# A change to a kernel

A Trainium2 kernel in Tile for eight cores. Each change is traced through the code before it is run; then its result is given, and at the end why.

## The inputs

From the reference program:

~~~python
kernel_name = 'mk_seq_preln_d1_jaxref_r8_ea6a46'
_drawn_inputs = setup_float32
def setup_float32(seed: int=0):
    np.random.seed(seed)
    _w = jnp.asarray
    def _L0_attn_setup():
        import jax, jax.numpy as jnp
        import numpy as np
        NQ, NKV, HD, SW = (32, 8, 64, 64)
        QM = NQ // NKV
        def _rope_tables(L):
            inv_freq = (1.0 / 1024.0) ** jnp.linspace(0.0, 1.0, HD // 4)
            inv_freq = jnp.concatenate([inv_freq, jnp.zeros(HD // 4)])
            theta = jnp.arange(L, dtype=jnp.float32)[:, None] * inv_freq[None, :]
            return (jnp.cos(theta), jnp.sin(theta))
        def _apply_rope(x, cos, sin):
            x1, x2 = jnp.split(x, 2, axis=-1)
            return jnp.concatenate([x1 * cos + x2 * sin, -x1 * sin + x2 * cos], axis=-1)
        key = jax.random.key(0)
        k1, k2, k3 = jax.random.split(key, 3)
        B, L, D = (1, 256, 256)
        x = jax.random.normal(k1, (B, L, D), jnp.float32)
        W_qkv = jax.random.normal(k2, (D, (NQ + 2 * NKV) * HD), jnp.float32) * 0.02
        W_out = jax.random.normal(k3, (NQ * HD, D), jnp.float32) * 0.02
        s = jnp.zeros((1, NKV, QM), jnp.float32)
        return {'x': x, 'W_qkv': W_qkv, 'W_out': W_out, 's': s}
    _L0_attn_in = _L0_attn_setup()
    def _L0_ffn_setup():
        import math
        import jax, jax.numpy as jnp
        import numpy as np
        NUM_EXPERTS = 8
        TOP_K = 2
        CAP_FACTOR = 1.25
        D_MODEL = 256
        D_HIDDEN = 1024
        B, S = (4, 256)
        key = jax.random.key(0)
        ks = jax.random.split(key, 6)
        x = jax.random.normal(ks[0], (B, S, D_MODEL), dtype=jnp.float32)
        gating_w = jax.random.normal(ks[1], (D_MODEL, NUM_EXPERTS), dtype=jnp.float32) * (1.0 / math.sqrt(D_MODEL))
        w1 = jax.random.normal(ks[2], (NUM_EXPERTS, D_MODEL, D_HIDDEN), dtype=jnp.float32) * (1.0 / math.sqrt(D_MODEL))
        b1 = jnp.zeros((NUM_EXPERTS, D_HIDDEN), dtype=jnp.float32)
        w2 = jax.random.normal(ks[3], (NUM_EXPERTS, D_HIDDEN, D_MODEL), dtype=jnp.float32) * (1.0 / math.sqrt(D_HIDDEN))
        b2 = jnp.zeros((NUM_EXPERTS, D_MODEL), dtype=jnp.float32)
        return {'x': x, 'gating_w': gating_w, 'w1': w1, 'b1': b1, 'w2': w2, 'b2': b2}
    _L0_ffn_in = _L0_ffn_setup()
    _d = {'L0_attn_x': _L0_attn_in['x'], 'L0_attn_W_qkv': _L0_attn_in['W_qkv'], 'L0_attn_W_out': _L0_attn_in['W_out'], 'L0_attn_s': _L0_attn_in['s'], 'L0_ffn_gating_w': _L0_ffn_in['gating_w'], 'L0_ffn_w1': _L0_ffn_in['w1'], 'L0_ffn_b1': _L0_ffn_in['b1'], 'L0_ffn_w2': _L0_ffn_in['w2'], 'L0_ffn_b2': _L0_ffn_in['b2']}
    _x0 = _d['L0_attn_x']
    _d['L0_attn_x'] = jax.random.normal(jax.random.fold_in(jax.random.key(0), 1), (4, 512, 256), dtype=_x0.dtype)
    del _x0
    return _d
def setup_float32(seed=0):
    import zlib
    import numpy as np
    out = dict(_drawn_inputs(seed))
    spreads = {'L0_attn_s': (0.0, 0.1), 'L0_ffn_b1': (0.0, 0.1), 'L0_ffn_b2': (0.0, 0.1)}
    factors = {}
    for name, (base, spread) in spreads.items():
        noise = np.random.default_rng([zlib.crc32(name.encode()), seed]).standard_normal(out[name].shape)
        drawn = base * np.exp(spread * noise) if base else spread * noise
        out[name] = jnp.asarray(drawn.astype(out[name].dtype))
    for name, factor in factors.items():
        out[name] = (out[name] * factor).astype(out[name].dtype)
    return out
def setup_inputs():
    return {k: jnp.asarray(v).astype(jnp.bfloat16) for k, v in setup_float32(0).items()}
~~~

## The kernel

This version passes the check below. Parts that the changes do not touch are left out, as marked.

~~~python
from contextlib import ExitStack
import numpy as np
import ml_dtypes
import concourse.tile as tile
import concourse.bass as bass
from concourse import mybir
from concourse.libnrt import PhysicalAddress, get_dma_mask_from_physical, logical_to_physical_core_id
F32 = mybir.dt.float32
BF16 = mybir.dt.bfloat16
I32 = mybir.dt.int32
U32 = mybir.dt.uint32
ALU = mybir.AluOpType
ACT = mybir.ActivationFunctionType
AX = mybir.AxisListType
GROUPS = [list(range(8))]
S = 96
SU = 16
SI = S // SU
CAP = 640.0
H = SI // 2
def input_shard_spec():
    return {"L0_attn_x": (("core_a", "core_b"), "hbm", None)}
def _shared_consts():
    p = np.arange(128)
    ident = np.eye(128)
    tri = (p[:, None] < p[None, :]).astype(np.float64)
    ones = np.ones((128, 128))
    trim = tri - 256.0 * ident
    i8 = np.broadcast_to(np.arange(8), (128, 8))
    q = np.arange(256)
    m0 = 1.0 - ((q[None, :] >= p[:, None]) & (q[None, :] < p[:, None] + 64))
    iota = np.broadcast_to(np.repeat(np.arange(S) - 256.0, 8), (128, S * 8))
    return np.concatenate([ident, trim, ones, m0, i8, iota], axis=1).astype(ml_dtypes.bfloat16)
def _core_consts():
# ... lines 35 to 43 left out
        mask = np.ones((128, 64), np.float32)
# ... lines 45 to 50 left out
    return out
def bc(ap, dim, n):
    a = ap.unsqueeze(dim)
    shape = list(a.shape)
    shape[dim] = n
    return a.to_broadcast(shape)
def kernel(tc: tile.TileContext, ins: dict, outs: list) -> None:
# ... lines 58 to 63 left out
    V, A, G, PE = nc.vector, nc.scalar, nc.gpsimd, nc.tensor
    sconst = nc.inline_tensor(_shared_consts(), name="sconst")
    cconst = nc.inline_tensor(_core_consts(), name="cconst")
    with ExitStack() as es:
        const = es.enter_context(tc.tile_pool(name="const", bufs=1))
        big = es.enter_context(tc.tile_pool(name="big", bufs=1))
        work = es.enter_context(tc.tile_pool(name="work", bufs=2))
        small = es.enter_context(tc.tile_pool(name="small", bufs=2))
        PS = bass.MemoryType.PSUM
        ps_o = es.enter_context(tc.tile_pool(name="ps_o", bufs=2, space=PS))
        ps_m = es.enter_context(tc.tile_pool(name="ps_m", bufs=2, space=PS))
        scores = es.enter_context(ExitStack())
        ps_s = scores.enter_context(tc.tile_pool(name="ps_s", bufs=2, space=PS))
        A.preload_act_table_set("natural_log_exp_and_others")
        xt = big.tile([128, 2, 256], BF16, name="xt")
        nc.sync.dma_start(out=xt[:], in_=x_flat.rearrange("(t p) d -> p t d", p=128))
        cst = const.tile([128, 648], BF16, name="cst")
        nc.scalar.dma_start(out=cst[:], in_=sconst[:, 0:648])
        ident, trim, ones, m0 = (cst[:, 0:128], cst[:, 128:256], cst[:, 256:384], cst[:, 384:640])
        i8 = cst[:, 640:648]
        wq = big.tile([128, 2, 3072], BF16, name="wq")
# ... lines 85 to 88 left out
        cc_t = const.tile([128, 200], F32, name="cc_t")
# ... lines 90 to 92 left out
        wo = big.tile([128, 16, 256], BF16, name="wo")
        sink = const.tile([128, 32], BF16, name="sink")
        nc.scalar.dma_start(out=sink[:], in_=s_in.rearrange("o g m -> (o g m)").unsqueeze(0).to_broadcast([128, 32]))
        gwb = const.tile([128, 2, 8], BF16, name="gwb")
        nc.scalar.dma_start(out=gwb[:], in_=gw.rearrange("(k p) e -> p k e", p=128))
        w1s = big.tile([128, 2, 1024], BF16, name="w1s")
        w2s = big.tile([128, 8, 256], BF16, name="w2s")
        b1b = const.tile([128, 8], BF16, name="b1b")
        b2b = const.tile([128, 256], BF16, name="b2b")
        iota = const.tile([128, S * 8], BF16, name="iota")
        def late_loads():
            for t in (wo[:, 0, 0:1], w1s[:, 0, 0:1], w2s[:, 0, 0:1], iota[:, 0:1], b1b[:, 0:1], b2b[:, 0:1]):
                G.tensor_copy(t, vf[:, 0, 0, 0:1])
            nc.sync.dma_start(out=wo[:], in_=wout.rearrange("(b p) n -> p b n", p=128))
            nc.sync.dma_start(out=iota[:], in_=sconst[:, 648:648 + S * 8])
            nc.sync.dma_start(out=w1s[:], in_=w1[bass.ds(pid, 1), :, :].rearrange("o (k p) h -> p (o k) h", p=128))
            nc.sync.dma_start(out=w2s[:], in_=w2[bass.ds(pid, 1), :, :].rearrange("o (k p) h -> p (o k) h", p=128))
            nc.sync.dma_start(out=b1b[:], in_=b1[bass.ds(pid, 1), :].rearrange("o (k p) -> p (o k)", p=128))
            nc.sync.dma_start(out=b2b[:], in_=b2[bass.ds(pid, 1), :].to_broadcast([128, 256]))
            G.tensor_copy(b1f[:], b1b[:])
        epsc = const.tile([128, 1], F32, name="epsc")
        G.memset(epsc[:], 1e-5)
        warm = const.tile([128, 512], BF16, name="warm")
        G.memset(warm[:], 0.0)
        def rstd_of(mv, n, name, r=None):
            if r is None:
                r = small.tile([128, n], F32, name="rs" + name)
            ln = small.tile([128, n], F32, name="ln" + name)
            A.activation(ln[:], mv[:, :, 1], ACT.Ln, bias=epsc[:])
            A.activation(r[:], ln[:], ACT.Exp, scale=-0.5)
            return r
        def stats(src, mv):
            st = small.tile([128, 6], F32, name="bnst", bufs=4)
            V.bn_stats(st[:], src)
            V.bn_aggr(mv, st[:])
        qTa = big.tile([128, 4, 4, 256], BF16, name="qTa")
        qT = [qTa[:, j, :, :] for j in range(4)]
        kTo, kTf = (big.tile([128, 4, 256], BF16, name="kT" + n) for n in "of")
        vo, vf = (big.tile([128, 2, 8, 65], BF16, name="v" + n) for n in "of")
        aT = big.tile([128, 16, 256], BF16, name="aT")
        xnT = big.tile([128, 2, 256], BF16, name="xnT")
        G.memset(vo[:, :, :, 64:65], 1.0)
        def k_tile(kt):
            return (kTo, kTf)[kt // 2][:, :, (kt % 2) * 128:(kt % 2 + 1) * 128]
        def v_tile(kt):
            return (vo, vf)[kt // 2][:, kt % 2, :, :]
        den_all = big.tile([128, 8, 2, 4], F32, name="den_all")
        esink = const.tile([128, 32], F32, name="esink")
        m3 = const.tile([128, 64], BF16, name="m3")
        cs_v = cc_t[:, 0:128].rearrange("p (t c f j) -> p t c f j", t=2, c=2, f=2)
        def ln_tiles(ts, name):
            mv = small.tile([128, len(ts), 2], F32, name="mv" + name)
            for i, t in enumerate(ts):
                stats(xt[:, t, :], mv[:, i, :])
            r = rstd_of(mv, len(ts), name)
            xn = [work.tile([128, 256], BF16, name="xn") for t in ts]
            for i, t in enumerate(ts):
                V.tensor_scalar(xn[i][:], xt[:, t, :], mv[:, i, 0:1], r[:, i:i + 1], ALU.subtract, ALU.mult)
            return xn
        def ln_transpose(xn):
            for t in range(2):
                pt = ps_m.tile([128, 2, 128], BF16, name="pt", tag="m")
                for k in range(2):
                    PE.transpose(pt[:, k, :], xn[t][:, k * 128:(k + 1) * 128], ident)
                (A.copy if t == 0 else V.tensor_copy)(xnT[:, :, t * 128:(t + 1) * 128], pt[:])
        def project(pp, t, w):
            for k in range(2):
                PE.matmul(pp, lhsT=xnT[:, k, t * 128:(t + 1) * 128], rhs=w(k), start=(k == 0), stop=(k == 1))
        def q_cols(j, mp):
            return lambda k: wq[:, k, j * 512:(j + 1) * 512].rearrange("p (g m d) -> p m g d", g=2, m=4)[:, 2 * mp:2 * mp + 2, :, :]
        def rope(pp, nh, name, pass_eng, evac=None):
            r = work.tile([128, 2, nh * 64], BF16, name="r" + name)
            t1 = work.tile([128, 2, nh, 2, 16], BF16, name="t1" + name)
            t2 = work.tile([128, 2, nh, 2, 16], BF16, name="t2" + name)
            view = lambda ap: ap.rearrange("p t (h f r j) -> p t h f r j", h=nh, f=2, r=2, j=16)
            v16 = lambda ap: ap.rearrange("p t (g r j) -> p t g r j", r=2, j=16)
            if evac is not None:
                evac(r[:], pp)
                src = r[:]
            else:
                src = pp
            v, rv = view(src), view(r[:])
            cs, sn = cs_v[:, :, 0, :, :], cs_v[:, :, 1, :, :]
            V.tensor_tensor(t1[:], v[:, :, :, :, 0, :], bc(cs, 2, nh), ALU.mult)
            for f in range(2):
                V.tensor_tensor(t2[:, :, :, f, :], v[:, :, :, 1 - f, 0, :], bc(sn[:, :, f, :], 2, nh), ALU.mult)
            if evac is None:
                for pe_, ts in pass_eng:
                    pe_(v16(r[:])[:, ts, :, 1, :], v16(src)[:, ts, :, 1, :])
            V.tensor_tensor(rv[:, :, :, :, 0, :], t1[:], t2[:], ALU.add)
            return r
        def each_t(f):
            return [(f, 0), (f, 1)]
        def both_t(f):
            return [(f, slice(0, 2))]
        def heads_T(pt, r, nb):
            for b in range(nb):
                for t in range(2):
                    PE.transpose(pt[:, b, t, :], r[:, t, b * 128:(b + 1) * 128], ident)
        def do_v(t, copy):
            pp = ps_o.tile([128, 512], F32, name="pv", tag="o")
            project(pp[:], t, lambda k: wq[:, k, 2560:3072])
            copy(vo[:, t, :, 0:64], pp[:].rearrange("p (h d) -> p h d", h=8))
        def q_proj(j, mp, pass_eng):
            pp = ps_m.tile([128, 2, 256], F32, name="pp", tag="m")
            for t in range(2):
                project(pp[:, t, :], t, q_cols(j, mp))
            return rope(pp[:], 4, "q", pass_eng)
        def q_trans(j, mp, r):
            pt = ps_m.tile([128, 2, 2, 128], BF16, name="ptq", tag="m")
            heads_T(pt, r, 2)
            V.tensor_copy(qTa[:, j, 2 * mp:2 * mp + 2, :], pt[:].rearrange("p m t c -> p m (t c)"))
        def score(j, mp, kt, eng=None):
            sc = ps_s.tile([128, 2, 2, 256], F32, name="sc", tag="sc")
            for g in range(2):
                PE.matmul(sc[:, g, :, :], lhsT=k_tile(kt)[g * 64:(g + 1) * 64, j, :],
                          rhs=qT[j][g * 64:(g + 1) * 64, 2 * mp:2 * mp + 2, :], start=True, stop=True)
            pe = work.tile([128, 4, 256], BF16, name="pe%d" % kt)
            A.activation(pe[:], sc[:].rearrange("p a b q -> p (a b) q"), ACT.Exp, scale=0.125)
            if kt == 0:
                (eng or G).tensor_tensor(pe[:, :, 0:192], pe[:, :, 0:192], bc(m0[:, 0:192], 1, 4), ALU.mult)
            elif kt == 1:
                (eng or G).tensor_tensor(pe[:, :, 128:256], pe[:, :, 128:256], bc(m0[:, 0:128], 1, 4), ALU.mult)
            elif kt == 3:
                (eng or G).tensor_tensor(pe[:, :, 0:64], pe[:, :, 0:64], bc(m3[:], 1, 4), ALU.mult)
            return pe
        acc = big.tile([128, 2, 256], F32, name="acc")
        class Av:
            def __init__(self, n, j, mp, P):
                self.n, self.j, self.mp, self.P, self.at = n, j, mp, P, [None, None]
            def av(self, qt):
                j, mp, P = self.j, self.mp, self.P
                o = ps_o.tile([128, 4, 65], F32, name="o", tag="o")
                for g in range(2):
                    for mm in range(2):
                        for kt in range(4):
                            PE.matmul(o[:, g * 2 + mm, :], lhsT=P[kt][:, g * 2 + mm, qt * 128:(qt + 1) * 128],
                                      rhs=v_tile(kt)[:, 2 * j + g, :], start=(kt == 0), stop=(kt == 3))
                den = den_all[:, self.n, qt, :]
                es_v = esink[:].rearrange("p (j g m) -> p j g m", j=4, g=2)[:, j, :, 2 * mp:2 * mp + 2]
                V.tensor_tensor(den.rearrange("p (g m) -> p g m", g=2),
                                o[:, :, 64].rearrange("p (g m) -> p g m", g=2), es_v, ALU.add)
                rd = small.tile([128, 4], F32, name="rd")
                V.reciprocal(rd[:], den)
                self.at[qt] = at = work.tile([128, 4, 64], BF16, name="at", bufs=4)
                V.tensor_tensor(at[:], o[:, :, 0:64], bc(rd[:], 2, 64), ALU.mult)
            def tr(self, qts=(0, 1), copy=None):
                n = len(qts)
                pa = ps_m.tile([128, 2, n, 128], BF16, name="pa", tag="m")
                for i, qt in enumerate(qts):
                    for g in range(2):
                        PE.transpose(pa[:, g, i, :], self.at[qt][:, 2 * g:2 * g + 2, :].rearrange("p a d -> p (a d)"), ident)
                dst = aT[:].rearrange("p (j g m) q -> p j g m q", j=4, g=2)[:, self.j, :, self.mp, qts[0] * 128:(qts[-1] + 1) * 128]
                (copy or V.tensor_copy)(dst, pa[:].rearrange("p g q c -> p g (q c)"))
        def outproj(blocks, first, qts=(0, 1)):
            y = ps_m.tile([128, 2, 256], F32, name="y", tag="m")
            for qt in qts:
                for i, b in enumerate(blocks):
                    PE.matmul(y[:, qt, :], lhsT=aT[:, b, qt * 128:(qt + 1) * 128], rhs=wo[:, b, :],
                              start=(i == 0), stop=(i == len(blocks) - 1))
            q0, q1 = qts[0], qts[-1] + 1
            V.tensor_tensor(acc[:, q0:q1, :], y[:, q0:q1, :], xt[:, q0:q1, :] if first else acc[:, q0:q1, :], ALU.add)
        its = [(j, mp) for j in range(4) for mp in range(2)]
        blk = lambda j, mp: [4 * j + mp, 4 * j + 2 + mp]
        identf = const.tile([128, 128], F32, name="identf")
        G.tensor_copy(identf[:], ident)
        gwf = const.tile([128, 2, 8], F32, name="gwf")
        G.tensor_copy(gwf[:], gwb[:])
        i8f = const.tile([128, 8], F32, name="i8f")
        G.tensor_copy(i8f[:], i8)
        onesf = const.tile([128, 128], F32, name="onesf")
        G.memset(onesf[:], 1.0 / 256.0)
        b1f = const.tile([128, 8], F32, name="b1f")
        gc = const.tile([128, 2, 8], F32, name="gc")
        gc2 = const.tile([128, 2, 2, 8], BF16, name="gc2")
        woT = big.tile([128, 2, 8, 128], BF16, name="woT")
        wg = big.tile([128, 8, 2, 8], BF16, name="wg")
        wgf = big.tile([128, 8, 8], F32, name="wgf")
        def gate_centre():
            pg = ps_m.tile([128, 8], F32, name="pg", tag="m")
            for k in range(2):
                PE.matmul(pg[:], lhsT=onesf[:], rhs=gwf[:, k, :], start=(k == 0), stop=(k == 1))
            V.tensor_tensor(gc[:], gwf[:], bc(pg[:], 1, 2), ALU.subtract)
            V.tensor_copy(gc2[:, :, 0, :], gc[:])
            V.tensor_tensor(gc2[:, :, 1, :], gc[:], gc2[:, :, 0, :], ALU.subtract)
        def wo_transpose(h):
            pw_ = ps_m.tile([128, 2, 4, 128], BF16, name="pw_", tag="m")
            for i in range(4):
                for k in range(2):
                    PE.transpose(pw_[:, k, i, :], wo[:, 8 + 4 * h + i, k * 128:(k + 1) * 128], ident)
            V.tensor_copy(woT[:, :, 4 * h:4 * h + 4, :], pw_[:])
        def gate_wo():
            pwg = ps_o.tile([128, 8, 2, 8], F32, name="pwg", tag="o")
            for i in range(8):
                for k in range(2):
                    PE.matmul(pwg[:, i, :, :], lhsT=woT[:, k, i, :], rhs=gc2[:, k, :, :], start=(k == 0), stop=(k == 1))
            V.tensor_copy(wgf[:], pwg[:, :, 1, :])
            V.tensor_tensor(wgf[:], pwg[:, :, 0, :], wgf[:], ALU.add)
            V.tensor_copy(wg[:, :, 0, :], wgf[:])
            V.tensor_tensor(wg[:, :, 1, :], wgf[:], wg[:, :, 0, :], ALU.subtract)
        x2 = acc
        ahl = big.tile([128, 2, 2, 256], BF16, name="ahl")
        x2T = big.tile([128, 2, 256], F32, name="x2T")
        lgp = big.tile([128, 2, 8], F32, name="lgp")
        lg = big.tile([128, 2, 8], F32, name="lg")
        mx = big.tile([128, 2, 8], F32, name="mx")
        mv2 = big.tile([128, 2, 2], F32, name="mv2")
        rstd2 = big.tile([128, 2], F32, name="rstd2")
        M = big.tile([128, 2, 8], BF16, name="M")
        nb = big.tile([128, 2, 256], BF16, name="nb")
        poss = big.tile([128, 2, 8], BF16, name="poss")
        D = [big.tile([128, SI, SU, 8], BF16, name="D%d" % t) for t in range(2)]
        cnt = big.tile([128, 8], F32, name="cnt")
        send = [big.tile([128, 2, 8, S // 2], BF16, name="send%d" % h) for h in range(2)]
        ok = big.tile([128, 64], BF16, name="ok")
        okl = big.tile([128, 64], BF16, name="okl")
        fl = big.tile([128, 1], I32, name="fl")
        def x2_transpose(t):
            pn = ps_m.tile([128, 2, 128], F32, name="pn", tag="m")
            for k in range(2):
                PE.transpose(pn[:, k, :], x2[:, t, k * 128:(k + 1) * 128], identf[:])
            V.tensor_copy(x2T[:, :, t * 128:(t + 1) * 128], pn[:])
        def x2_logits(dst, t):
            pl = ps_m.tile([128, 8], F32, name="pl", tag="m")
            for k in range(2):
                PE.matmul(pl[:], lhsT=x2T[:, k, t * 128:(t + 1) * 128], rhs=gc[:, k, :], start=(k == 0), stop=(k == 1))
            V.tensor_copy(dst[:, t, :], pl[:])
        def norm2(t):
            V.tensor_scalar(nb[:, t, :], x2[:, t, :], mv2[:, t, 0:1], rstd2[:, t:t + 1], ALU.subtract, ALU.mult)
        def slots(flagged):
            pos = ps_o.tile([128, 2, 8], F32, name="pos", tag="o")
# ... lines 324 to 327 left out
            pc = ps_o.tile([128, 72], F32, name="pc", tag="o")
            for t in range(2):
                PE.matmul(pc[:, 0:8], lhsT=ones, rhs=M[:, t, :], start=(t == 0), stop=(t == 1))
            if flagged:
                PE.matmul(pc[:, 8:72], lhsT=ones, rhs=ok[:], start=True, stop=True)
                with nc.allow_low_precision("a sum of small whole numbers"):
                    V.tensor_reduce(fl[:], pc[:], AX.X, ALU.add)
            A.copy(cnt[:], pc[:, 0:8])
        def build_D(t):
            iov = iota[:].rearrange("p (i u e) -> p i u e", u=SU, e=8)
            V.tensor_tensor(D[t][:], iov, bc(bc(poss[:, t, :], 1, SU), 1, SI), ALU.is_equal)
        allr = [[big.tile([128, 4, 256], BF16, name="allr%d_%d" % (f, t)) for t in range(2)] for f in range(2)]
        def warm_up(n, pool=ps_s, tag="sc"):
            pw = pool.tile([128, 512], F32, name="pw", tag=tag)
            for i in range(n):
                PE.matmul(pw[:], lhsT=warm[:, 0:128], rhs=warm[:], start=True, stop=True)
        def hop(src, dst):
            ps, pd = (logical_to_physical_core_id(c, node, trn_type="TRN2") for c in (src, dst))
            return get_dma_mask_from_physical(ps, pd), PhysicalAddress.from_phys(pd)
        def exchange():
            nonlocal node
            pieces = [(kTo[:, 0, :], kTf[:, 0, :]), (vo[:], vf[:]), (kTo[:, 1:4, :], kTf[:, 1:4, :])]
            with tc.collective(replica_groups=GROUPS, shared_outs=[d for _, d in pieces], sems=4) as cc:
                passed = cc.remote_sem_update_broadcast(cc.sems[3]).ins
                for arm in tc.SwitchCoreId([mybir.EngineType.Pool]):
                    node = arm.node_id_4 & 1
                    me = arm.logical % 8
                    other = arm.logical - me + (me ^ 1)
                    mask, pa = hop(arm.logical, other)
                    for i, (src, dst) in enumerate(pieces):
                        cc.remote_dma(dst, src, remote_sem=cc.sems[i], pid=pa.pnc, routing_id=pa.rid, dma_engine_mask=mask)
                    for i, (src, dst) in enumerate(pieces):
                        cc.wait_inc(cc.sems[i], bin(mask).count("1"), acquire=[dst])
                cc.wait_inc(cc.sems[3], passed.remote_sem_inc(), acquire=[vf[:]])
        node = 0
        with tc.manual_schedule(engines={mybir.EngineType.PE}):
            warm_up(6)
            xa = ln_tiles((0, 1), "a")
            ln_transpose(xa)
            pk0 = ps_m.tile([128, 2, 128], F32, name="pk0", tag="m")
            for t in range(2):
                project(pk0[:, t, :], t, lambda k: wq[:, k, 2048:2176])
            rk0 = rope(pk0[:], 2, "k0", both_t(V.tensor_copy))
            pp0 = ps_m.tile([128, 2, 256], F32, name="pp", tag="m")
            for t in range(2):
                project(pp0[:, t, :], t, q_cols(0, 0))
            rq = rope(pp0[:], 4, "q", None, evac=A.copy)
            pp1 = ps_s.tile([128, 2, 2, 256], F32, name="pp1", tag="sc")
            for t in range(2):
                project(pp1[:, 0, t, :], t, q_cols(0, 1))
            do_v(0, A.copy)
            pkr = ps_s.tile([128, 2, 512], F32, name="pkr", tag="sc")
            for t in range(2):
                project(pkr[:, t, 0:384], t, lambda k: wq[:, k, 2176:2560])
            do_v(1, A.copy)
            ptk = ps_m.tile([128, 2, 128], BF16, name="ptk", tag="m")
            heads_T(ptk[:].unsqueeze(1), rk0, 1)
            V.tensor_copy(kTo[:, 0, :], ptk[:].rearrange("p t c -> p (t c)"))
            q_trans(0, 0, rq)
            G.tensor_copy(m3[:], cc_t[:, 128:192])
            A.activation(esink[:], sink[:], ACT.Exp)
            rq = rope(pp1[:, 0, :, :], 4, "q", None, evac=A.copy)
            rkr = rope(pkr[:, :, 0:384], 6, "kr", None, evac=A.copy)
            avs = []
            pend_q = None
            for n, (j, mp) in enumerate(its):
                P = [None] * 4
                for idx, kt in enumerate((0, 1, 2, 3) if n == 0 else (3, 0, 1, 2)):
                    P[kt] = score(j, mp, kt, eng=V if n in (0, 7) else None)
                    if n == 0:
                        if idx == 0:
                            q_trans(0, 1, rq)
                            ptr = ps_o.tile([128, 3, 2, 128], BF16, name="ptr", tag="o")
                            heads_T(ptr, rkr, 3)
                            V.tensor_copy(kTo[:, 1:4, :], ptr[:].rearrange("p j t c -> p j (t c)"))
                        elif idx == 1:
                            exchange()
                            late_loads()
                    if idx == 0 and 0 < n < 7:
                        pend_q = q_proj(*its[n + 1], both_t(V.tensor_copy))
                    if idx == 0:
                        if n >= 2:
                            avs[n - 2].tr()
                        if n == 7:
                            for a in allr[0] + allr[1]:
                                G.tensor_copy(a[:, 0, 0:1], P[kt][:, 0, 0:1])
                                G.memset(a[:], 0.0)
                            x2_transpose(0)
                            x2_transpose(1)
                    if idx == 1:
                        if n:
                            avs[n - 1].av(0)
                    elif idx == 2:
                        if n:
                            avs[n - 1].av(1)
                        if 0 < n < 7:
                            q_trans(*its[n + 1], pend_q)
                        if n == 7:
# ... lines 426 to 428 left out
                            V.tensor_tensor(ahl[:, 1, :, :], acc[:], ahl[:, 0, :, :], ALU.subtract)
                    elif idx == 3:
                        if n == 1:
                            gate_centre()
# ... lines 433 to 437 left out
                        if n in (3, 4, 5, 6):
                            jj = (n - 3) // 2
                            outproj(blk(jj, 0) + blk(jj, 1), first=(jj == 0), qts=((n - 3) % 2,))
                avs.append(Av(n, j, mp, P))
            y3 = ps_s.tile([128, 2, 512], F32, name="y3", tag="sc")
            def y3_add(t, blocks, start=False, stop=False):
                for i, b in enumerate(blocks):
                    PE.matmul(y3[:, t, 0:256], lhsT=aT[:, b, t * 128:(t + 1) * 128], rhs=wo[:, b, :],
                              start=start and i == 0, stop=stop and i == len(blocks) - 1)
            for t in range(2):
                y3_add(t, range(8, 12), start=True)
            avs[6].tr()
        dv = den_all[:].rearrange("p n q m -> p (n q m)")
        with tc.manual_schedule(engines={mybir.EngineType.PE, mybir.EngineType.DVE, mybir.EngineType.Activation}):
            last = avs[7]
            last.av(0)
            last.av(1)
            G.tensor_scalar(okl[:], dv, 1e-20, -1.0, ALU.is_ge, ALU.mult)
            G.tensor_scalar(ok[:], dv, 1e25, None, ALU.is_le)
            G.tensor_tensor(ok[:], ok[:], okl[:], ALU.mult)
            plw = ps_s.tile([128, 2, 512], F32, name="plw", tag="sc")
            def logits_add(t, blocks, start=False, stop=False):
                for i, b in enumerate(blocks):
                    for hl in range(2):
                        PE.matmul(plw[:, t, 0:8], lhsT=aT[:, b, t * 128:(t + 1) * 128], rhs=wg[:, b - 8, hl, :],
                                  start=start and i == 0 and hl == 0, stop=stop and i == len(blocks) - 1 and hl == 1)
# ... lines 464 to 481 left out
            sts = [small.tile([128, 6], F32, name="bnst", bufs=4) for t in range(2)]
# ... lines 483 to 490 left out
            nmr = small.tile([128, 1], F32, name="nmr")
# ... lines 492 to 498 left out
        with tc.If(safe > 512 - 8192), tc.tile_pool(name="fb", bufs=1) as fb:
            neg = [fb.tile([128, 512], F32, name="neg%d" % t) for t in range(2)]
            m3p = fb.tile([128, 128], BF16, name="m3p")
# ... lines 502 to 505 left out
            for t, kt, src in ((0, 0, m0[:, 0:128]), (1, 0, m0[:, 128:256]), (1, 1, m0[:, 0:128]), (0, 3, m3p[:])):
                pm = ps_m.tile([128, 128], BF16, name="pm", tag="m")
# ... lines 508 to 511 left out
            kc = fb.tile([128, 512], BF16, name="kc")
            vc = fb.tile([128, 4, 2, 64], BF16, name="vc")
            sj = fb.tile([128, 2, 4], F32, name="sj")
            qj = fb.tile([128, 4, 256], BF16, name="qj")
            woj = fb.tile([128, 4, 256], BF16, name="woj")
            atj = fb.tile([128, 2, 2, 4, 64], BF16, name="atj")
            aTj = fb.tile([128, 4, 256], BF16, name="aTj")
            qc = fb.tile([128, 256], BF16, name="qc")
            one = lambda ap: ap.rearrange("p o c -> p (o c)")
            with tc.For_i(0, 4, 1) as j:
# ... lines 522 to 529 left out
                with tc.For_i(0, 4, 1) as m:
                    A.copy(qc[:], one(qj[:, bass.ds(m, 1), :]))
                    for qt in range(2):
                        for g in range(2):
                            sp = ps_s.tile([128, 512], F32, name="sp", tag="sc")
                            PE.matmul(sp[:], lhsT=qc[g * 64:(g + 1) * 64, qt * 128:(qt + 1) * 128],
                                      rhs=kc[g * 64:(g + 1) * 64, :], start=True, stop=True)
                            sm = fb.tile([128, 512], F32, name="sm", bufs=2)
                            V.tensor_tensor(sm[:], sp[:], neg[qt][:], ALU.add)
                            ng = fb.tile([128, 1], F32, name="ng", bufs=2)
# ... lines 540 to 543 left out
                            pf_ = fb.tile([128, 512], BF16, name="pf_", bufs=2)
                            dn_ = fb.tile([128, 2], F32, name="dn_", bufs=2)
                            A.activation(pf_[:], sm[:], ACT.Exp, bias=ng[:], scale=0.125, accum_out=dn_[:, 0:1])
                            A.activation(dn_[:, 1:2], sh, ACT.Exp, bias=ng[:])
                            rf_ = fb.tile([128, 1], F32, name="rf_", bufs=2)
                            V.tensor_tensor(rf_[:], dn_[:, 0:1], dn_[:, 1:2], ALU.add)
                            V.reciprocal(rf_[:], rf_[:])
                            pp_ = ps_m.tile([128, 4, 128], BF16, name="pp_", tag="m")
                            for kt in range(4):
                                PE.transpose(pp_[:, kt, :], pf_[:, kt * 128:(kt + 1) * 128], ident)
                            pT = fb.tile([128, 4, 128], BF16, name="pT", bufs=2)
                            V.tensor_copy(pT[:], pp_[:])
                            of = ps_o.tile([128, 64], F32, name="of", tag="o")
# ... lines 557 to 559 left out
                paj = ps_m.tile([128, 4, 2, 128], BF16, name="paj", tag="m")
# ... lines 561 to 564 left out
                yj = ps_m.tile([128, 2, 256], F32, name="yj", tag="m")
                for t in range(2):
                    for b in range(4):
                        PE.matmul(yj[:, t, :], lhsT=aTj[:, b, t * 128:(t + 1) * 128], rhs=woj[:, b, :], start=(b == 0), stop=(b == 3))
                V.tensor_tensor(acc[:], acc[:], yj[:], ALU.add)
            ix = fb.tile([128, 2, 8], U32, name="ix")
            ixf = fb.tile([128, 2, 8], F32, name="ixf")
            o1 = fb.tile([128, 2, 8], F32, name="o1")
            o2 = fb.tile([128, 2, 8], F32, name="o2")
# ... lines 574 to 579 left out
            V.tensor_copy(ixf[:], ix[:])
            V.tensor_tensor(o1[:], bc(i8f[:], 1, 2), bc(ixf[:, :, 0], 2, 8), ALU.is_equal)
            V.tensor_tensor(o2[:], bc(i8f[:], 1, 2), bc(ixf[:, :, 1], 2, 8), ALU.is_equal)
            V.tensor_tensor(M[:], o1[:], o2[:], ALU.add)
            slots(False)
            rstd_of(mv2, 2, "d", rstd2)
# ... lines 586 to 589 left out
        ps_f = es.enter_context(tc.tile_pool(name="ps_f", bufs=4, space=PS))
        E3 = {mybir.EngineType.PE, mybir.EngineType.DVE, mybir.EngineType.Activation}
        with tc.manual_schedule(engines=E3):
            pbs = [[ps_f.tile([128, 512], F32, name="pb", tag="f") for dt in range(2)] for h in range(2)]
            def pb_mm(t, h, dt):
                PE.matmul(pbs[h][dt][:, 0:H * 128], lhsT=nb[:, t, dt * 128:(dt + 1) * 128],
                          rhs=D[t][:, h * H:(h + 1) * H, :, :].rearrange("p i u e -> p (i u e)"),
                          start=(t == 0), stop=(t == 1))
# ... lines 598 to 600 left out
            for h in range(2):
                for dt in range(2):
                    pb_mm(1, h, dt)
                    (V.tensor_copy if dt == 0 else A.copy)(
                        send[h][:, dt, :, :].rearrange("p e (i u) -> p e i u", u=SU),
                        pbs[h][dt][:, 0:H * 128].rearrange("p (i u e) -> p e i u", i=H, e=8))
            warm_up(8, ps_f, "f")
        recv = [big.tile([128, 2, 8, S // 2], BF16, name="recv%d" % h) for h in range(2)]
        rcnt = big.tile([128, 8, 8], F32, name="rcnt")
        with tc.collective(replica_groups=GROUPS, shared_outs=[recv[0][:], recv[1][:], rcnt[:]], sems=3) as cc:
            i1 = cc.remote_dma_broadcast_einops(rcnt[:], cnt[:], remote_sem=cc.sems[2], repeat="R p f -> S p R f")
            i0 = [cc.remote_dma_broadcast_einops(recv[d][:], send[d][:], remote_sem=cc.sems[d],
                                                 rearrange="R P d S F -> S P d R F") for d in range(2)]
            cc.wait_inc(cc.sems[2], i1, acquire=[rcnt[:]])
            for d in range(2):
                cc.wait_inc(cc.sems[d], i0[d], acquire=[recv[d][:]])
        ngm = big.tile([128, 2], F32, name="ngm")
        V.scalar_tensor_tensor(ngm[:], mx[:, :, 0], -1.0, rstd2[:], ALU.mult, ALU.mult)
        ex = big.tile([128, 2, 8], F32, name="ex")
        z = big.tile([128, 2], F32, name="z")
        for t in range(2):
            A.activation(ex[:, t, :], lg[:, t, :], ACT.Exp, bias=ngm[:, t:t + 1], scale=rstd2[:, t:t + 1], accum_out=z[:, t:t + 1])
        V.tensor_tensor(ex[:], ex[:], M[:], ALU.mult)
        dn = big.tile([128, 2], F32, name="dn")
# ... lines 625 to 627 left out
        Wt = big.tile([128, 2, 8], F32, name="Wt")
        V.tensor_tensor(Wt[:], ex[:], bc(dn[:], 2, 8), ALU.mult)
        prior = big.tile([128, 8, 8], F32, name="prior")
        V.tensor_tensor(prior[:], rcnt[:], bc(cc_t[:, 192:200], 2, 8), ALU.mult)
        base = big.tile([128, 8], F32, name="base")
        V.tensor_reduce(base[:], prior[:].rearrange("p r e -> p e r"), AX.X, ALU.add)
        gp = big.tile([128, 2, 8], F32, name="gp")
        V.tensor_tensor(gp[:], poss[:], bc(base[:], 1, 2), ALU.add)
        wv = big.tile([128, 2, 8], BF16, name="wv")
        V.scalar_tensor_tensor(wv[:], gp[:], CAP - 256.0, Wt[:], ALU.is_lt, ALU.mult)
        wx = big.tile([128, 2, 8], F32, name="wx")
        V.scalar_tensor_tensor(wx[:], poss[:], S - 256.0, wv[:], ALU.is_ge, ALU.mult)
        wxn = big.tile([128, 16], BF16, name="wxn")
        V.tensor_scalar(wxn[:], wx[:].rearrange("p t e -> p (t e)"), 0.0, None, ALU.is_gt)
        pk = ps_m.tile([128, 16], F32, name="pk", tag="m")
        PE.matmul(pk[:], lhsT=ones, rhs=wxn[:], start=True, stop=True)
        flo = big.tile([128, 1], I32, name="flo")
# ... lines 645 to 648 left out
        C = big.tile([128, SI, 256], BF16, name="C")
        hT = [[big.tile([128, H, 8, SU], BF16, name="hT%d_%d" % (h, k)) for k in range(8)] for h in range(2)]
        ysend = [big.tile([128, H, 256], BF16, name="ysend%d" % h) for h in range(2)]
        Dw = []
        for t in range(2):
            dw = work.tile([128, SI, 8, SU], BF16, name="Dw")
            G.tensor_tensor(dw[:], D[t][:].rearrange("p i u e -> p i e u"), bc(bc(wv[:, t, :], 1, SI), 3, SU), ALU.mult)
            Dw.append(dw)
        def c_transpose(t, h):
            pcm = ps_m.tile([128, H, 128], BF16, name="pcm", tag="m")
            for i in range(H):
                PE.transpose(pcm[:, i, :], Dw[t][:, h * H + i, :, :].rearrange("p e u -> p (e u)"), ident)
            V.tensor_copy(C[:, h * H:(h + 1) * H, t * 128:(t + 1) * 128], pcm[:])
        with tc.manual_schedule(engines=E3):
            for h in range(2):
                for hk in range(8):
                    ph = ps_f.tile([128, 512], F32, name="ph", tag="f")
# ... lines 666 to 675 left out
                for i in range(H):
                    py = ps_o.tile([128, 256], F32, name="py", tag="o")
# ... lines 678 to 681 left out
        with tc.If(over > 0, preferred_fallthrough_block=False), tc.tile_pool(name="ob", bufs=1) as ob:
            nbT = ob.tile([128, 2, 256], BF16, name="nbT")
            for t in range(2):
                for k in range(2):
                    pt_ = ps_m.tile([128, 128], BF16, name="pt_", tag="m")
                    PE.transpose(pt_[:], nb[:, t, k * 128:(k + 1) * 128], ident)
                    V.tensor_copy(nbT[:, k, t * 128:(t + 1) * 128], pt_[:])
            with tc.For_i(0, 8, 1) as e:
                w1e = ob.tile([128, 2, 1024], BF16, name="w1e")
                nc.sync.dma_start(out=w1e[:], in_=w1[bass.ds(e, 1), :, :].rearrange("o (k p) h -> p (o k) h", p=128))
                w2e = ob.tile([128, 8, 256], BF16, name="w2e")
                nc.sync.dma_start(out=w2e[:], in_=w2[bass.ds(e, 1), :, :].rearrange("o (k p) h -> p (o k) h", p=128))
                b1e = ob.tile([128, 8], BF16, name="b1e")
                nc.sync.dma_start(out=b1e[:], in_=b1[bass.ds(e, 1), :].rearrange("o (k p) -> p (o k)", p=128))
                b2e = ob.tile([128, 256], BF16, name="b2e")
                nc.sync.dma_start(out=b2e[:], in_=b2[bass.ds(e, 1), :].to_broadcast([128, 256]))
                b1ef = ob.tile([128, 8], F32, name="b1ef")
                V.tensor_copy(b1ef[:], b1e[:])
                he = ob.tile([128, 8, 256], BF16, name="he")
                for hk in range(8):
                    pe_ = ps_f.tile([128, 256], F32, name="pe_", tag="f")
# ... lines 703 to 706 left out
                for t in range(2):
                    po_ = ps_o.tile([128, 256], F32, name="po_", tag="o")
# ... lines 709 to 711 left out
                    ye = ob.tile([128, 256], F32, name="ye")
                    V.tensor_tensor(ye[:], po_[:], b2e[:], ALU.add)
                    V.scalar_tensor_tensor(x2[:, t, :], ye[:], wx[:, t, bass.ds(e, 1)], x2[:, t, :], ALU.mult, ALU.add)
        yrecv = [big.tile([128, H, 256], BF16, name="yrecv%d" % h) for h in range(2)]
        with tc.collective(replica_groups=GROUPS, shared_outs=[yrecv[0][:], yrecv[1][:]], sems=2) as cc:
            i0 = [cc.remote_dma_broadcast_einops(yrecv[h][:], ysend[h][:], remote_sem=cc.sems[h],
                                                 rearrange="R (S u) i f -> S (R u) i f", sizes={"u": SU}) for h in range(2)]
            for h in range(2):
                cc.wait_inc(cc.sems[h], i0[h], acquire=[yrecv[h][:]])
        fin = [big.tile([128, 256], BF16, name="fin%d" % t) for t in range(2)]
        with tc.manual_schedule(engines=E3):
            pf = [ps_m.tile([128, 256], F32, name="pf", tag="m") for t in range(2)]
# ... lines 724 to 731 left out
        pieces = [(0, 0), (0, 1), (1, 0), (1, 1)]
        with tc.collective(replica_groups=GROUPS, shared_outs=[allr[f][t][:] for f, t in pieces], sems=4) as cc:
            for arm in tc.SwitchCoreId([mybir.EngineType.Pool]):
# ... lines 735 to 741 left out
                if me == 0:
                    for f, t in pieces:
                        total = sum(bin(hop(root + 4 * f + r, root)[0]).count("1") for r in range(4))
                        cc.wait_inc(cc.sems[f * 2 + t], total, acquire=[allr[f][t][:]])
        for i, (f, t) in enumerate(pieces):
            (nc.sync if i % 2 == 0 else nc.scalar).dma_start(out=ov[f, t], in_=allr[f][t][:])
~~~

## The check

Each version is built for the chip and then run in the instruction-level simulator with its race detector on. The run must end, and the outputs must be finite and agree with the reference within bounds. A version can fail by a data race, a semaphore race, a deadlock, NaN or inf, wrong values, a read of memory that it has not written, or a refusal by the build. The simulator fills memory that was never written with NaN and refuses most reads of bytes that still belong to an earlier tile. Tile gives a tile its slot at its first write; tiles of one tag take their slots in the order in which the code first writes them, while other ready work may be reordered; a deadlock over slots is found when the kernel is built. The race detector takes semaphore waits and drains, with what follows from them, as order. Queue order serves between TensorE's matmuls and transposes, except in the row-tile case below; on another engine it does not order a compute instruction's write after an earlier compute instruction's read, whatever the distance. It also counts as data races, when nothing orders them, two engines on one PSUM bank and 32-partition quadrant, reads included; two matmuls from different row tiles of one tiling mode into one bank and quadrant; and two Pool instructions in which different Q7 cores both read or both write the same 16 partitions, the cores being counted from each operand's start partition. A wait on an engine's compute instruction covers its earlier compute instructions. Most reads of SBUF or PSUM bytes last written under another tensor's name are refused, padding included.

## Change 1, to the kernel above

~~~diff
--- before.py
+++ after.py
@@ -160,7 +160,7 @@
                 PE.matmul(pp, lhsT=xnT[:, k, t * 128:(t + 1) * 128], rhs=w(k), start=(k == 0), stop=(k == 1))
         def q_cols(j, mp):
             return lambda k: wq[:, k, j * 512:(j + 1) * 512].rearrange("p (g m d) -> p m g d", g=2, m=4)[:, 2 * mp:2 * mp + 2, :, :]
-        def rope(pp, nh, name, pass_eng, evac=None):
+        def rope(pp, nh, name, evac=None, eng=V):
             r = work.tile([128, 2, nh * 64], BF16, name="r" + name)
             t1 = work.tile([128, 2, nh, 2, 16], BF16, name="t1" + name)
             t2 = work.tile([128, 2, nh, 2, 16], BF16, name="t2" + name)
@@ -168,23 +168,18 @@
             v16 = lambda ap: ap.rearrange("p t (g r j) -> p t g r j", r=2, j=16)
             if evac is not None:
                 evac(r[:], pp)
-                src = r[:]
-            else:
-                src = pp
-            v, rv = view(src), view(r[:])
-            cs, sn = cs_v[:, :, 0, :, :], cs_v[:, :, 1, :, :]
-            V.tensor_tensor(t1[:], v[:, :, :, :, 0, :], bc(cs, 2, nh), ALU.mult)
-            for f in range(2):
-                V.tensor_tensor(t2[:, :, :, f, :], v[:, :, :, 1 - f, 0, :], bc(sn[:, :, f, :], 2, nh), ALU.mult)
-            if evac is None:
-                for pe_, ts in pass_eng:
-                    pe_(v16(r[:])[:, ts, :, 1, :], v16(src)[:, ts, :, 1, :])
-            V.tensor_tensor(rv[:, :, :, :, 0, :], t1[:], t2[:], ALU.add)
-            return r
-        def each_t(f):
-            return [(f, 0), (f, 1)]
-        def both_t(f):
-            return [(f, slice(0, 2))]
+            def rotate():
+                src = pp if evac is None else r[:]
+                v, rv = view(src), view(r[:])
+                cs, sn = cs_v[:, :, 0, :, :], cs_v[:, :, 1, :, :]
+                eng.tensor_tensor(t1[:], v[:, :, :, :, 0, :], bc(cs, 2, nh), ALU.mult)
+                for f in range(2):
+                    eng.tensor_tensor(t2[:, :, :, f, :], v[:, :, :, 1 - f, 0, :], bc(sn[:, :, f, :], 2, nh), ALU.mult)
+                if evac is None:
+                    eng.tensor_copy(v16(r[:])[:, :, :, 1, :], v16(src)[:, :, :, 1, :])
+                eng.tensor_tensor(rv[:, :, :, :, 0, :], t1[:], t2[:], ALU.add)
+                return r
+            return rotate
         def heads_T(pt, r, nb):
             for b in range(nb):
                 for t in range(2):
@@ -193,29 +188,30 @@
             pp = ps_o.tile([128, 512], F32, name="pv", tag="o")
             project(pp[:], t, lambda k: wq[:, k, 2560:3072])
             copy(vo[:, t, :, 0:64], pp[:].rearrange("p (h d) -> p h d", h=8))
-        def q_proj(j, mp, pass_eng):
+        def q_proj(j, mp):
             pp = ps_m.tile([128, 2, 256], F32, name="pp", tag="m")
             for t in range(2):
                 project(pp[:, t, :], t, q_cols(j, mp))
-            return rope(pp[:], 4, "q", pass_eng)
+            return rope(pp[:], 4, "q")
         def q_trans(j, mp, r):
             pt = ps_m.tile([128, 2, 2, 128], BF16, name="ptq", tag="m")
             heads_T(pt, r, 2)
             V.tensor_copy(qTa[:, j, 2 * mp:2 * mp + 2, :], pt[:].rearrange("p m t c -> p m (t c)"))
-        def score(j, mp, kt, eng=None):
+        def score(j, mp, kt):
             sc = ps_s.tile([128, 2, 2, 256], F32, name="sc", tag="sc")
             for g in range(2):
                 PE.matmul(sc[:, g, :, :], lhsT=k_tile(kt)[g * 64:(g + 1) * 64, j, :],
                           rhs=qT[j][g * 64:(g + 1) * 64, 2 * mp:2 * mp + 2, :], start=True, stop=True)
             pe = work.tile([128, 4, 256], BF16, name="pe%d" % kt)
             A.activation(pe[:], sc[:].rearrange("p a b q -> p (a b) q"), ACT.Exp, scale=0.125)
+            return pe
+        def mask(pe, kt, eng=G):
             if kt == 0:
-                (eng or G).tensor_tensor(pe[:, :, 0:192], pe[:, :, 0:192], bc(m0[:, 0:192], 1, 4), ALU.mult)
+                eng.tensor_tensor(pe[:, :, 0:192], pe[:, :, 0:192], bc(m0[:, 0:192], 1, 4), ALU.mult)
             elif kt == 1:
-                (eng or G).tensor_tensor(pe[:, :, 128:256], pe[:, :, 128:256], bc(m0[:, 0:128], 1, 4), ALU.mult)
+                eng.tensor_tensor(pe[:, :, 128:256], pe[:, :, 128:256], bc(m0[:, 0:128], 1, 4), ALU.mult)
             elif kt == 3:
-                (eng or G).tensor_tensor(pe[:, :, 0:64], pe[:, :, 0:64], bc(m3[:], 1, 4), ALU.mult)
-            return pe
+                eng.tensor_tensor(pe[:, :, 0:64], pe[:, :, 0:64], bc(m3[:], 1, 4), ALU.mult)
         acc = big.tile([128, 2, 256], F32, name="acc")
         class Av:
             def __init__(self, n, j, mp, P):
@@ -360,51 +356,61 @@
                         cc.wait_inc(cc.sems[i], bin(mask).count("1"), acquire=[dst])
                 cc.wait_inc(cc.sems[3], passed.remote_sem_inc(), acquire=[vf[:]])
         node = 0
-        with tc.manual_schedule(engines={mybir.EngineType.PE}):
+        E3 = {mybir.EngineType.PE, mybir.EngineType.DVE, mybir.EngineType.Activation}
+        avs = []
+        with tc.manual_schedule(engines=E3):
             warm_up(6)
             xa = ln_tiles((0, 1), "a")
+            A.activation(esink[:], sink[:], ACT.Exp)
             ln_transpose(xa)
             pk0 = ps_m.tile([128, 2, 128], F32, name="pk0", tag="m")
             for t in range(2):
                 project(pk0[:, t, :], t, lambda k: wq[:, k, 2048:2176])
-            rk0 = rope(pk0[:], 2, "k0", both_t(V.tensor_copy))
-            pp0 = ps_m.tile([128, 2, 256], F32, name="pp", tag="m")
-            for t in range(2):
-                project(pp0[:, t, :], t, q_cols(0, 0))
-            rq = rope(pp0[:], 4, "q", None, evac=A.copy)
+            rk0 = rope(pk0[:], 2, "k0", A.copy, G)()
+            rq = q_proj(0, 0)()
             pp1 = ps_s.tile([128, 2, 2, 256], F32, name="pp1", tag="sc")
             for t in range(2):
                 project(pp1[:, 0, t, :], t, q_cols(0, 1))
+            rot_q1 = rope(pp1[:, 0, :, :], 4, "q", A.copy)
             do_v(0, A.copy)
-            pkr = ps_s.tile([128, 2, 512], F32, name="pkr", tag="sc")
-            for t in range(2):
-                project(pkr[:, t, 0:384], t, lambda k: wq[:, k, 2176:2560])
-            do_v(1, A.copy)
             ptk = ps_m.tile([128, 2, 128], BF16, name="ptk", tag="m")
             heads_T(ptk[:].unsqueeze(1), rk0, 1)
             V.tensor_copy(kTo[:, 0, :], ptk[:].rearrange("p t c -> p (t c)"))
+            do_v(1, A.copy)
             q_trans(0, 0, rq)
+            pkr = ps_s.tile([128, 2, 512], F32, name="pkr", tag="sc")
+            for t in range(2):
+                project(pkr[:, t, 0:384], t, lambda k: wq[:, k, 2176:2560])
+            rot_kr = rope(pkr[:, :, 0:384], 6, "kr", A.copy)
             G.tensor_copy(m3[:], cc_t[:, 128:192])
-            A.activation(esink[:], sink[:], ACT.Exp)
-            rq = rope(pp1[:, 0, :, :], 4, "q", None, evac=A.copy)
-            rkr = rope(pkr[:, :, 0:384], 6, "kr", None, evac=A.copy)
-            avs = []
-            pend_q = None
-            for n, (j, mp) in enumerate(its):
+            rq = rot_q1()
+            P = [None] * 4
+            P[0] = score(0, 0, 0)
+            q_trans(0, 1, rq)
+            P[1] = score(0, 0, 1)
+            rkr = rot_kr()
+            rot_q = q_proj(*its[2])
+            P[2] = score(0, 0, 2)
+            ptr = ps_o.tile([128, 3, 2, 128], BF16, name="ptr", tag="o")
+            heads_T(ptr, rkr, 3)
+            V.tensor_copy(kTo[:, 1:4, :], ptr[:].rearrange("p j t c -> p j (t c)"))
+            exchange()
+            late_loads()
+            rq = rot_q()
+            mask(P[0], 0, V)
+            P[3] = score(0, 0, 3)
+            mask(P[1], 1, V)
+            mask(P[3], 3, V)
+            avs.append(Av(0, 0, 0, P))
+        with tc.manual_schedule(engines={mybir.EngineType.PE}):
+            for n, (j, mp) in list(enumerate(its))[1:]:
                 P = [None] * 4
-                for idx, kt in enumerate((0, 1, 2, 3) if n == 0 else (3, 0, 1, 2)):
-                    P[kt] = score(j, mp, kt, eng=V if n in (0, 7) else None)
-                    if n == 0:
-                        if idx == 0:
-                            q_trans(0, 1, rq)
-                            ptr = ps_o.tile([128, 3, 2, 128], BF16, name="ptr", tag="o")
-                            heads_T(ptr, rkr, 3)
-                            V.tensor_copy(kTo[:, 1:4, :], ptr[:].rearrange("p j t c -> p j (t c)"))
-                        elif idx == 1:
-                            exchange()
-                            late_loads()
-                    if idx == 0 and 0 < n < 7:
-                        pend_q = q_proj(*its[n + 1], both_t(V.tensor_copy))
+                for idx, kt in enumerate((3, 0, 1, 2)):
+                    P[kt] = score(j, mp, kt)
+                    mask(P[kt], kt, V if n == 7 else G)
+                    if idx == 0 and n < 6:
+                        rot_q = q_proj(*its[n + 2])
+                        rq_next = rot_q()
                     if idx == 0:
                         if n >= 2:
                             avs[n - 2].tr()
@@ -415,13 +421,12 @@
                             x2_transpose(0)
                             x2_transpose(1)
                     if idx == 1:
-                        if n:
-                            avs[n - 1].av(0)
+                        avs[n - 1].av(0)
                     elif idx == 2:
-                        if n:
-                            avs[n - 1].av(1)
-                        if 0 < n < 7:
-                            q_trans(*its[n + 1], pend_q)
+                        avs[n - 1].av(1)
+                        if n < 7:
+                            q_trans(*its[n + 1], rq)
+                            rq = rq_next
                         if n == 7:
                             x2_logits(lgp, 0)
                             x2_logits(lgp, 1)
@@ -588,7 +593,6 @@
                 norm2(t)
         scores.close()
         ps_f = es.enter_context(tc.tile_pool(name="ps_f", bufs=4, space=PS))
-        E3 = {mybir.EngineType.PE, mybir.EngineType.DVE, mybir.EngineType.Activation}
         with tc.manual_schedule(engines=E3):
             pbs = [[ps_f.tile([128, 512], F32, name="pb", tag="f") for dt in range(2)] for h in range(2)]
             def pb_mm(t, h, dt):
~~~

### Trace

1. The diff, hunk by hunk.
- `rope` loses `pass_eng` and gains `eng=V`. It now evacuates at once and returns a closure `rotate`; tags `rq`, `t1q`, `t2q`, `rk0` and `rkr` in `work` keep their shapes.
- `each_t` and `both_t` are removed.
- `q_proj` returns the closure; `score` loses its masking; a new `mask(pe, kt, eng=G)` does it.
- `E3` and `avs` are defined earlier.
- The first block becomes `manual_schedule(engines=E3)`. `rk0` rotates on `G`, `ptk` moves between the two `do_v` calls, and `pkr` moves after `q_trans(0, 0, rq)`.
- The n = 0 iteration is unrolled by hand, with `exchange()` at a new place among the scores.
- The loop runs n = 1 to 7 and projects `its[n + 2]`, two iterations ahead.
- The later `E3` definition is removed.

2. Operands of `rope(pk0[:], 2, "k0", A.copy, G)()`. Could Pool touch PSUM? `evac(r[:], pp)` is `A.copy` from `pk0` to SBUF, and `src = pp if evac is None else r[:]` selects `r`. Every Pool operand (`r`, `t1`, `t2`, `cs_v` of `cc_t`) is then in SBUF. The Trainium skill says GpSimd cannot access PSUM, and none of these operands is there. For `rope(pp[:], 4, "q")` the engine is Vector, with one PSUM input beside an SBUF table, which is within the one-PSUM-input rule. Legal.

3. Slots of `rq`, two of them. Tile 0 is its[0], written in `q_proj(0, 0)()` and read by `q_trans(0, 0, rq)`. Tile 1 is its[1], first written by the `A.copy` in `rope(pp1...)` and read by `q_trans(0, 1, rq)`. Tile 2 (its[2]) is first written inside `rot_q()`, after both transposes have been issued, so slot 0 is free. In the loop, n = 1 writes tile 3 (its[3]) into slot 1, whose reader came in the prologue, and transposes tile 2 at idx 2. At n = 4 idx 0, its[6] takes the slot of its[4], transposed at n = 3 idx 2. The last projection is n = 5 (its[7]), transposed at n = 6 idx 2; the reassignment `rq = rq_next` at n = 6 is never read. No slot deadlock here.

4. PSUM slots in the prologue.
- `sc` (two slots of two banks): `pw`, `pp1`, `pkr`, score 0, score 1, score 2, score 3. `pp1` and `pkr` are evacuated by `A.copy` at their `rope` calls, before scores 0 and 1 respectively in Activation's order. Score 2 waits for the Exp of score 0, score 3 for that of score 1; both precede.
- `m`: `pt`, `pt`, `pk0`, `pp`, `ptk`, `ptq`, `ptq`, `pp` of its[2]. That last `pp` stays held until `rot_q()`. No further `m` tile is first written before it, and Vector's earlier work up to `rot_q()` is the `kTo[:, 1:4, :]` copy, fed by `ptr`.
- `o`: `pv`, `pv`, `ptr`; both `pv` are copied out by Activation first.
Each producer precedes its consumer in the three forced orders, so no cycle appears.

5. Does masking still come before use? P[0], P[1] and P[3] are masked by Vector before `avs.append(Av(0, 0, 0, P))`, and `av(0)` of that object is issued only at n = 1 idx 1. kt = 2 never had a mask. `m3` is written by `G.tensor_copy(m3[:], ...)` before `mask(P[3], 3, V)`. In the loop `mask` directly follows `score`. This holds.

6. Who writes each score's keys? `k_tile(kt)` is `(kTo, kTf)[kt // 2][...]`.
- `score(0, 0, 0)` and `score(0, 0, 1)` read `kTo[:, 0, :]`, which Vector filled from `ptk`. Closed.
- `score(0, 0, 2)` reads `kTf[g * 64:(g + 1) * 64, 0, 0:128]` as `lhsT`.
- `score(0, 0, 3)` reads `kTf[..., 0, 128:256]`.
The only writes of `kTf` in the printed lines are the pieces `(kTo[:, 0, :], kTf[:, 0, :])` and `(kTo[:, 1:4, :], kTf[:, 1:4, :])` in `exchange()`, completed by `cc.wait_inc(cc.sems[i], ..., acquire=[dst])`.

7. Order of those accesses. Before the change, `exchange()` ran at idx 1 of n = 0, after score kt = 1 and before kt = 2. Now the text is `P[2] = score(0, 0, 2)`, then `ptr`, `heads_T(ptr, rkr, 3)`, the copy to `kTo[:, 1:4, :]`, and only then `exchange()`. Does a semaphore still carry the received keys to score 2? The waits `acquire=[dst]` order only accesses traced after them, and score 2 is traced before. Tile derives read-after-write from an earlier write in trace order; there is none. It can at most make the incoming write wait for this read. TensorE is manually ordered, so score 2 also precedes the `heads_T(ptr, rkr, 3)` that feeds the exchange's last piece; it cannot slip after the exchange.

8. Could some other line initialise `kTf` first? It is created by `kTo, kTf = (big.tile(...))`, and every line from there to the call is printed, except those in `slots`, whose body runs later, and the loop lines of n ≥ 1. The only memsets nearby are `vo[:, :, :, 64:65]`, `epsc`, `warm` and `onesf`. `big` has `bufs=1`, and no other tile bears this name. So the matmul for kt = 2 has as its stationary operand 128 key columns that nobody has written, on all eight cores and every schedule.

9. Remaining places. `score(0, 0, 3)` comes after `exchange()`, so it is ordered. `vf` is first read in `late_loads` and `av`, both after the exchange. The local name `mask` in `exchange` is its own local variable and does not disturb the new function. The removed helpers `both_t` and `each_t` have no remaining caller in the printed lines. `E3` is defined before its later uses.

10. Weighing. The slot, operand and mask questions close. The `kTf` read in `P[2] = score(0, 0, 2)` has no prior writer and is certain. NaN in P[2] would be its consequence, and an early peer write a lesser possibility behind the collective's readiness. The read itself comes first, whether the builder or the simulator notices it. The forecast is a failure through a read of memory that was never written.

Verdict before the run: it reads memory that it has not written, or goes out of bounds (chance of passing: 3 in 100).

### Result

The version read memory that it had not written, or went out of bounds.

~~~text
concourse.bass_interp.WorkerFailure: Worker process crashed during simulation: 1 (exit code 1), 2 (exit code 1), 3 (exit code 1), 4 (exit code 1), 5 (exit code 1), 6 (exit code 1), 7 (exit code 1), 8 (exit code 1)
Worker 1 raised RuntimeError: Attempt to read data for sbuf tensor kTf_146 (id: 22) accessed memory that's uninitialized
(The other workers' errors are in this exception's `raised`, and on stderr.)
~~~

## Trying a fix

Steps 6 to 8 found this fault. The message's kTf_146 is the `kTf` that `score(0, 0, 2)` reads as `lhsT` before `exchange()`; workers 1 to 8 all crashed, and worker 1's error is shown. That score must be traced after the exchange, whose `acquire=[dst]` then orders it.

~~~diff
--- before.py
+++ after.py
@@ -391,5 +391,4 @@
             rkr = rot_kr()
             rot_q = q_proj(*its[2])
-            P[2] = score(0, 0, 2)
             ptr = ps_o.tile([128, 3, 2, 128], BF16, name="ptr", tag="o")
             heads_T(ptr, rkr, 3)
@@ -397,4 +396,5 @@
             exchange()
             late_loads()
+            P[2] = score(0, 0, 2)
             rq = rot_q()
             mask(P[0], 0, V)
~~~

Both scores of received keys now follow the waits, so `kTf` is written first. The three `ptr` blocks and the `kTo[:, 1:4, :]` copy precede score 2 in queue order, so no core withholds a piece its peer awaits. The order of `sc` tiles is unchanged, and the held `pp` meets no new `m` tile before `rot_q()`. What remains is a fault later in the run that the early crash hid, in the rotation two ahead or the wider manual schedule. Chance of passing: 88 in 100.

The patched version passed the check.

The pass confirms that the moved score cures the fault: `P[2]` now follows the acquire of its keys, and the rest of change 1 stands. It gives up only that score's place ahead of `ptr` and `exchange()`. The forecast's "precede score 2 in queue order" fits the `ptr` transposes; the `kTo[:, 1:4, :]` copy runs on Vector and does not wait for score 2. The patched version was not run on a chip.

## Why change 1 failed

By the tools' settled semantics, a `cc.wait_inc` as used here executes nothing by itself; of this core's accesses of its `acquire=` buffers, only the later ones wait for the count. Before change 1, `exchange()` at idx 1 of n = 0 put the kt = 2 score on the later side. On a chip (not run) the code likewise gives this matmul no received keys, so the kt = 2 scores of n = 0 would be wrong.

The trace in hindsight. The forecast was right, by the real cause. Steps 6 to 8 decided it, and they hold: the printed lines write `kTf` only through the exchange, and nothing fills it before the kt = 2 read.

Step 4's "Vector's earlier work up to `rot_q()` is the `kTo[:, 1:4, :]` copy" is loosely put, but it holds for the work traced between `q_proj(*its[2])` and `rot_q()`: `rot_kr()` is traced before that projection and reads the evacuated `rkr`. The patched version keeps the tiles of each PSUM tag in the same order, and it passed.

The run settles step 10's doubt whether builder or simulator would object: the simulation workers did.

To carry over. When a change moves a collective or a read of what it receives, check that each read that needs the received data is still traced after the `cc.wait_inc` that acquires the buffer.
